# A change to a kernel

A Trainium2 kernel in raw Bass. Each change is traced through the code before it is run; then its result is given, and at the end why.

## The inputs

From the reference program:

~~~python
kernel_name = 'mk_xattn_seq_d4_seqx_r4_5f992f'
~~~

The reference program's inputs, by name, type and shape:

~~~text
x: float32 [16, 256, 256]
ctx_2048: float32 [16, 77, 512]
mask_S_fk1: float32 [256]
mask_S_fk0: float32 [256]
L0_xattn_wq: float32 [256, 256]
L0_xattn_wk: float32 [512, 64]
L0_xattn_wv: float32 [512, 64]
L0_xattn_wo: float32 [256, 256]
L0_xattn_norm_w: float32 [256]
L1_xattn_Wq: float32 [256, 1024]
L1_xattn_Wk: float32 [512, 1024]
L1_xattn_Wv: float32 [512, 1024]
L1_xattn_Wo: float32 [1024, 256]
L1_xattn_bo: float32 [256]
L1_xattn_token_indices_A: int32 [2]
L1_xattn_token_indices_B: int32 [2]
L2_xattn_Wq: float32 [256, 1024]
L2_xattn_Wk: float32 [512, 1024]
L2_xattn_Wv: float32 [512, 1024]
L2_xattn_Wo: float32 [1024, 256]
L2_xattn_bo: float32 [256]
L2_xattn_token_indices_A: int32 [2]
L2_xattn_token_indices_B: int32 [2]
L3_xattn_Wq: float32 [256, 1024]
L3_xattn_Wk: float32 [512, 1024]
L3_xattn_Wv: float32 [512, 1024]
L3_xattn_Wo: float32 [1024, 256]
L3_xattn_bo: float32 [256]
L3_xattn_token_indices_A: int32 [2]
L3_xattn_token_indices_B: int32 [2]
~~~

## The kernel

This version passes the check below.

~~~python
from contextlib import ExitStack
import concourse.bass as bass
from concourse import mybir
F32 = mybir.dt.float32
F32R = mybir.dt.float32r
I32 = mybir.dt.int32
ALU = mybir.AluOpType
ACT = mybir.ActivationFunctionType
AX = mybir.AxisListType
P = 128
LAYERS = 4
B, SQ, C = 16, 256, 256
SK, E = 77, 512
HEADS, HD = 16, 64
HD0, KVH0 = 16, 4
REP0 = HEADS // KVH0
CT, ET, QT = C // P, E // P, SQ // P
GB = 4
GROUPS = B // GB
GK, GQ = GB * SK, GB * SQ
HH = HEADS // 2
FLAT = HH * SK
HFLAT = FLAT // 2
FT = (FLAT + P - 1) // P
LAST = FLAT - (FT - 1) * P
HALVES = LAYERS * 2
UNITS = HALVES * GROUPS
ITEMS = GB * QT
MT = HEADS * HD // P
HMT = MT // 2
MATS = 2 * (LAYERS - 1)
N_G = HH * CT
N_U = GB * FT // 2
RCH = 512
EPS = 1e-5
SUPPRESS = 20.0
SCALE = HD ** -0.5
SCALE0 = HD0 ** -0.5
KV0_DMAS = KVH0 * 2 * REP0
def rows_of(t):
    return LAST if t == FT - 1 else P
def build(nc, xT, ctxT, wkv0, wkv, wheads, normw, bo, masks, tokens, outT):
    kv_dram = nc.dram_tensor("kv_dram", (UNITS, 2, P, HH * GK), F32, kind="Internal").ap()
    base_dram = nc.dram_tensor("base_dram", (UNITS, C, GQ), F32, kind="Internal").ap()
    query_dram = nc.dram_tensor("query_dram", (UNITS, C, GQ), F32, kind="Internal").ap()
    w_dram = nc.dram_tensor("w_dram", (HALVES, 2, HD, HH * C), F32, kind="Internal").ap()
    with ExitStack() as whole:
        def sb(name, shape, dt):
            return whole.enter_context(nc.sbuf_tensor(name, shape, dt))
        def sem(name):
            return whole.enter_context(nc.semaphore(name))
        ident = sb("ident", [P, P], F32)
        bo_sb = sb("bo_sb", [P, HALVES, CT], F32)
        key_is = sb("key_is", [4, LAYERS, GK], F32R)
        penalty = sb("penalty", [4, SQ], F32R)
        stored = [sem(f"stored{b}") for b in range(GB)]
        with ExitStack() as part:
            prepare(nc, part, xT, ctxT, wkv0, wkv, wheads, normw, bo, masks, tokens,
                    kv_dram, base_dram, query_dram, w_dram, ident, bo_sb, key_is, penalty, stored)
        with ExitStack() as part:
            attend(nc, part, kv_dram, base_dram, query_dram, w_dram,
                   ident, bo_sb, key_is, penalty, stored, outT)
def prepare(nc, ctx, xT, ctxT, wkv0, wkv, wheads, normw, bo, masks, tokens,
            kv_dram, base_dram, query_dram, w_dram, ident, bo_sb, key_is, penalty, stored):
    def sb(name, shape, dt):
        return ctx.enter_context(nc.sbuf_tensor(name, shape, dt))
    def sem(name):
        return ctx.enter_context(nc.semaphore(name))
    ctx_raw = sb("ctx_raw", [P, ET, B * SK], F32)
    ctx_hi = sb("ctx_hi", [P, ET, B * SK], F32R)
    ctx_lo = sb("ctx_lo", [P, ET, B * SK], F32R)
    w0_raw = sb("w0_raw", [P, ET, P], F32)
    w0_hi = sb("w0_hi", [P, ET, P], F32R)
    w0_lo = sb("w0_lo", [P, ET, P], F32R)
    w_raw = sb("w_raw", [P, ET, MT * P], F32)
    w_hi = [sb(f"w_hi{m}", [P, ET, MT * P], F32R) for m in range(2)]
    w_lo = [sb(f"w_lo{m}", [P, ET, MT * P], F32R) for m in range(2)]
    kv_hi = sb("kv_hi", [P, 2, HMT, GK], F32R)
    kv_lo = sb("kv_lo", [P, 2, HMT, GK], F32R)
    xr = sb("xr", [P, CT, RCH], F32)
    xsq = sb("xsq", [P, CT, RCH], F32)
    ms = sb("ms", [P, RCH], F32)
    root = sb("root", [P, RCH], F32)
    inv = sb("inv", [P, RCH], F32)
    corr = sb("corr", [P, RCH], F32)
    inv2 = sb("inv2", [P, RCH], F32)
    ones = sb("ones", [P, P], F32)
    kv_scale = sb("kv_scale", [P, 1], F32)
    nw = sb("nw", [P, CT], F32)
    nw2 = sb("nw2", [P, CT], F32)
    tok = sb("tok", [4, (LAYERS - 1) * 4], I32)
    tokf = sb("tokf", [4, (LAYERS - 1) * 4], F32)
    wrap = sb("wrap", [4, (LAYERS - 1) * 4], F32)
    keyno = sb("keyno", [4, SK], F32)
    rowno = sb("rowno", [4, 1], F32)
    sel = sb("sel", [4, 8], F32)
    is_a = sb("is_a", [4, SK], F32)
    is_b = sb("is_b", [4, SK], F32)
    other = sb("other", [4, SK], F32)
    mrow = sb("mrow", [4, SQ], F32)
    mhi = sb("mhi", [4, SQ], F32R)
    mlo = sb("mlo", [4, SQ], F32)
    ps = ctx.enter_context(nc.psum_tensor("proj_ps", [P, 8, 512], F32))
    small_in = sem("small_in")
    ctx_in = sem("ctx_in")
    w0_in = sem("w0_in")
    w_in = sem("w_in")
    w_copied = sem("w_copied")
    xr_in = sem("xr_in")
    xn_out = sem("xn_out")
    kv_out = [sem(f"kv_out{h}") for h in range(2)]
    consts = sem("consts")
    ctx_hi_done = sem("ctx_hi_done")
    ctx_lo_done = sem("ctx_lo_done")
    w0_hi_done = sem("w0_hi_done")
    w_hi_done = sem("w_hi_done")
    w_lo_done = sem("w_lo_done")
    squared = sem("squared")
    summed = sem("summed")
    ms_done = sem("ms_done")
    rooted = sem("rooted")
    xn_done = sem("xn_done")
    projected = sem("projected")
    kv_scaled = sem("kv_scaled")
    hi_done = sem("hi_done")
    lo_done = sem("lo_done")
    dve_step = sem("dve_step")
    x_v = xT.rearrange("(c p) q -> p c q", p=P)
    CPG = GQ // RCH
    block = ctx.enter_context(nc.Block())
    @block.gpsimd
    def _(pool):
        nc.gpsimd.memset(ones[:], 1.0).then_inc(consts, 1)
        nc.gpsimd.memset(ident[:], 0.0).then_inc(consts, 1)
        nc.gpsimd.iota(keyno[:], pattern=[[1, SK]], base=0, channel_multiplier=0,
                       allow_small_or_imprecise_dtypes=True).then_inc(consts, 1)
        nc.gpsimd.iota(rowno[:], pattern=[[0, 1]], base=0, channel_multiplier=1,
                       allow_small_or_imprecise_dtypes=True).then_inc(consts, 1)
        pool.wait_ge(consts, 4)
        nc.gpsimd.affine_select(out=ident[:], in_=ident[:], compare_op=ALU.not_equal, fill=1.0, base=0,
                                pattern=[[-1, P]], channel_multiplier=1).then_inc(consts, 1)
    @block.sync
    def _(sp):
        sp.dma_start(ctx_raw[:], ctxT.rearrange("(e p) k -> p e k", p=P)).then_inc(ctx_in, 16)
        sp.dma_start(w0_raw[:], wkv0.rearrange("(e p) n -> p e n", p=P)).then_inc(w0_in, 16)
        sp.dma_start(xr[:], x_v[:, :, 0:RCH]).then_inc(xr_in, 16)
        sp.dma_start(nw[:], normw).then_inc(small_in, 16)
        sp.dma_start(bo_sb[:].rearrange("p l c -> p (l c)"), bo).then_inc(small_in, 16)
        for r in range(4):
            sp.dma_start(mrow[r:r + 1, :], masks[r // 2:r // 2 + 1, :]).then_inc(small_in, 16)
            sp.dma_start(tok[r:r + 1, :], tokens).then_inc(small_in, 16)
        for g in range(GROUPS):
            for c in range(CT):
                sp.dma_start(base_dram[g, c * P:(c + 1) * P, :],
                             xT[c * P:(c + 1) * P, g * GQ:(g + 1) * GQ]).then_inc(stored[g], 16)
        sp.dma_start(w_dram, wheads).then_inc(w_copied, 16)
        sp.wait_ge(lo_done, GROUPS)
        for kv in range(2):
            for h in range(HEADS):
                for part, src in enumerate((kv_hi, kv_lo)):
                    r = kv * HD + (h // REP0) * HD0
                    u, s = (h // HH) * GROUPS, h % HH
                    sp.dma_start(
                        kv_dram[u:u + GROUPS, kv, part * HD:part * HD + HD0,
                                s * GK:(s + 1) * GK].rearrange("u p n -> p u n"),
                        src[r:r + HD0, 0, :, :].bitcast(F32)).then_inc(kv_out[kv], 16)
        def matrix(j, m, chunks):
            following = sp.snap((j + 1) % MATS)
            sp.wait_ge(w_lo_done, j + 1)
            sp.dma_start(w_raw[:], wkv[following].rearrange("(e p) n -> p e n", p=P)).then_inc(w_in, 16)
            with sp.Fori(0, GROUPS) as g:
                for half in range(2):
                    sp.wait_ge(lo_done, (j * GROUPS + g) * MT + (GROUPS + HMT * (half + 1)))
                    u = (j - m) * GROUPS + g + (2 + half) * GROUPS
                    for part, src in enumerate((kv_hi, kv_lo)):
                        for odd in range(2):
                            sp.dma_start(
                                kv_dram[u, m, part * HD:(part + 1) * HD, :].rearrange(
                                    "p (t s n) -> p t s n", t=HMT, s=2)[:, :, odd, :],
                                src[odd * HD:(odd + 1) * HD, half, :, :].bitcast(F32)
                            ).then_inc(kv_out[half], 16)
                if chunks:
                    n = m * GROUPS + g
                    nxt = sp.snap((n + 1) % (GROUPS * CPG))
                    group, place = sp.snap(n // CPG), sp.snap(n % CPG)
                    sp.wait_ge(xn_done, n + 1)
                    sp.dma_start(query_dram[group].rearrange("(c p) q -> p c q", p=P)[
                        :, :, bass.ds(place * RCH, RCH)], xr[:]).then_inc(xn_out, 16)
                    sp.wait_ge(xn_out, n * 16 + 16)
                    sp.dma_start(xr[:], x_v[:, :, bass.ds(nxt * RCH, RCH)]).then_inc(xr_in, 16)
        for m in range(2):
            matrix(m, m, True)
        with sp.Fori(1, LAYERS - 1) as l:
            for m in range(2):
                matrix(l * 2 + m, m, False)
        for half in range(2):
            sp.wait_ge(kv_out[half], 16 * (2 * HEADS + 4 * MATS * GROUPS))
        for g in range(GROUPS):
            sp.wait_ge(stored[g], 32)
        sp.wait_ge(xn_out, 16 * GROUPS * CPG)
        sp.wait_ge(xr_in, 16 * (GROUPS * CPG + 1))
        sp.wait_ge(w_copied, 16)
        sp.wait_ge(w_in, 16 * (MATS + 1))
    def matrices(eng, split, job):
        def matrix(j, m, chunks):
            for late in range(2):
                with eng.Fori(late * 2, late * 2 + 2) as g:
                    job(j, m, g, chunks)
                if not late:
                    split(j + 1, 1 - m)
        for m in range(2):
            matrix(m, m, True)
        with eng.Fori(1, LAYERS - 1) as l:
            for m in range(2):
                matrix(l * 2 + m, m, False)
    @block.scalar
    def _(act):
        def split(j, m):
            act.wait_ge(w_in, j * 16 + 16)
            for e in range(ET):
                last = nc.scalar.copy(w_hi[m][:, e, :], w_raw[:, e, :])
            last.then_inc(w_hi_done, 1)
        def job(j, m, g, chunks):
            n = j * GROUPS + g
            for mt in range(MT):
                if chunks and mt == 0:
                    act.wait_ge(xr_in, n * 16 + 16)
                    nc.scalar.activation(xsq[:], xr[:], ACT.Square).then_inc(squared, 1)
                if chunks and mt == 2:
                    act.wait_ge(ms_done, n + 1)
                    nc.scalar.activation(root[:], ms[:], ACT.Sqrt).then_inc(rooted, 1)
                act.wait_ge(projected, n * MT + (GROUPS + mt + 1))
                if mt % HMT == 0:
                    act.wait_ge(kv_out[mt // HMT], n * 64 + 16 * 2 * HEADS)
                dst, src = kv_hi[:, mt // HMT, mt % HMT, :], ps[:, mt % 4, 0:GK]
                if m == 0:
                    ins = nc.scalar.mul(dst, src, SCALE)
                else:
                    ins = nc.scalar.copy(dst, src)
                ins.then_inc(hi_done, 1)
        act.dma_start(w_raw[:], wkv[0].rearrange("(e p) n -> p e n", p=P)).then_inc(w_in, 16)
        act.wait_ge(w0_in, 16)
        nc.scalar.copy(w0_hi[:], w0_raw[:]).then_inc(w0_hi_done, 1)
        act.wait_ge(ctx_in, 16)
        for e in range(ET):
            nc.scalar.copy(ctx_hi[:, e, :], ctx_raw[:, e, :]).then_inc(ctx_hi_done, 1)
        split(0, 0)
        act.wait_ge(kv_scaled, 1)
        for g in range(GROUPS):
            act.wait_ge(projected, g + 1)
            nc.scalar.mul(kv_hi[:, 0, g, :], ps[:, g, 0:GK], kv_scale[:]).then_inc(hi_done, 1)
        for kv in range(2):
            act.wait_ge(kv_out[kv], 16 * 2 * HEADS)
        matrices(act, split, job)
    @block.vector
    def _(dve):
        steps = [0]
        def then_wait(ins):
            steps[0] += 1
            ins.then_inc(dve_step, 1)
            dve.wait_ge(dve_step, steps[0])
        def split(j, m):
            dve.wait_ge(w_hi_done, j + 1)
            nc.vector.tensor_tensor(w_lo[m][:], w_raw[:], w_hi[m][:].bitcast(F32),
                                    ALU.subtract).then_inc(w_lo_done, 1)
        def tile_lo(n, mt, m):
            dve.wait_ge(hi_done, n * MT + (GROUPS + mt + 1))
            dst, src = kv_lo[:, mt // HMT, mt % HMT, :], ps[:, mt % 4, 0:GK]
            hi = kv_hi[:, mt // HMT, mt % HMT, :].bitcast(F32)
            if m == 0:
                ins = nc.vector.scalar_tensor_tensor(dst, src, SCALE, hi, ALU.mult, ALU.subtract)
            else:
                ins = nc.vector.tensor_tensor(dst, src, hi, ALU.subtract)
            ins.then_inc(lo_done, 1)
        nc.vector.memset(kv_scale[0:HD, :], SCALE).then_inc(kv_scaled, 1)
        nc.vector.memset(kv_scale[HD:P, :], 1.0).then_inc(kv_scaled, 1)
        dve.wait_ge(w0_hi_done, 1)
        nc.vector.tensor_tensor(w0_lo[:], w0_raw[:], w0_hi[:].bitcast(F32), ALU.subtract)
        for e in range(ET):
            dve.wait_ge(ctx_hi_done, e + 1)
            nc.vector.tensor_tensor(ctx_lo[:, e, :], ctx_raw[:, e, :], ctx_hi[:, e, :].bitcast(F32),
                                    ALU.subtract).then_inc(ctx_lo_done, 1)
        split(0, 0)
        dve.wait_ge(kv_scaled, 2)
        for g in range(GROUPS):
            dve.wait_ge(hi_done, g + 1)
            nc.vector.scalar_tensor_tensor(kv_lo[:, 0, g, :], ps[:, g, 0:GK], kv_scale[:],
                                           kv_hi[:, 0, g, :].bitcast(F32),
                                           ALU.mult, ALU.subtract).then_inc(lo_done, 1)
        dve.wait_ge(small_in, 16 * 10)
        dve.wait_ge(consts, 5)
        then_wait(nc.vector.tensor_scalar(nw2[:], nw[:], SCALE0 / SCALE, None, ALU.mult))
        then_wait(nc.vector.tensor_scalar(sel[:, 0:1], rowno[:], 2.0, None, ALU.is_lt))
        then_wait(nc.vector.tensor_scalar(sel[:, 1:2], rowno[:], 2.0, None, ALU.is_ge))
        then_wait(nc.vector.tensor_scalar(sel[:, 4:5], rowno[:], 0.0, None, ALU.is_equal))
        then_wait(nc.vector.tensor_scalar(sel[:, 2:3], rowno[:], 2.0, sel[:, 4:5], ALU.is_equal, ALU.add))
        then_wait(nc.vector.tensor_scalar(sel[:, 3:4], sel[:, 2:3], -1.0, 1.0, ALU.mult, ALU.add))
        then_wait(nc.vector.tensor_scalar(mrow[:], mrow[:], -1.0, 1.0, ALU.mult, ALU.add))
        then_wait(nc.vector.tensor_scalar(mrow[:], mrow[:], -SUPPRESS, None, ALU.mult))
        then_wait(nc.vector.tensor_copy(mhi[:], mrow[:]))
        then_wait(nc.vector.tensor_tensor(mlo[:], mrow[:], mhi[:].bitcast(F32), ALU.subtract))
        then_wait(nc.vector.tensor_scalar(mlo[:], mlo[:], sel[:, 3:4], None, ALU.mult))
        then_wait(nc.vector.scalar_tensor_tensor(penalty[:], mhi[:].bitcast(F32), sel[:, 2:3], mlo[:],
                                                 ALU.mult, ALU.add))
        then_wait(nc.vector.tensor_copy(tokf[:], tok[:]))
        then_wait(nc.vector.tensor_scalar(wrap[:], tokf[:], 0.0, float(SK), ALU.is_lt, ALU.mult))
        then_wait(nc.vector.tensor_tensor(tokf[:], tokf[:], wrap[:], ALU.add))
        then_wait(nc.vector.memset(key_is[:, 0, :].bitcast(F32), 0.0))
        for l in range(1, LAYERS):
            k = (l - 1) * 4
            then_wait(nc.vector.tensor_scalar(is_a[:], keyno[:], tokf[:, k:k + 1], None, ALU.is_equal))
            then_wait(nc.vector.scalar_tensor_tensor(is_a[:], keyno[:], tokf[:, k + 1:k + 2], is_a[:],
                                                     ALU.is_equal, ALU.max))
            then_wait(nc.vector.tensor_scalar(is_b[:], keyno[:], tokf[:, k + 2:k + 3], None, ALU.is_equal))
            then_wait(nc.vector.scalar_tensor_tensor(is_b[:], keyno[:], tokf[:, k + 3:k + 4], is_b[:],
                                                     ALU.is_equal, ALU.max))
            then_wait(nc.vector.tensor_scalar(other[:], is_b[:], -1.0, 1.0, ALU.mult, ALU.add))
            then_wait(nc.vector.tensor_tensor(is_a[:], is_a[:], other[:], ALU.mult))
            then_wait(nc.vector.tensor_scalar(is_a[:], is_a[:], sel[:, 0:1], None, ALU.mult))
            then_wait(nc.vector.scalar_tensor_tensor(is_b[:], is_b[:], sel[:, 1:2], is_a[:], ALU.mult, ALU.add))
            for s in range(GB):
                then_wait(nc.vector.tensor_copy(key_is[:, l, s * SK:(s + 1) * SK], is_b[:]))
        before = steps[0]
        NS = 4
        def mean_square(n):
            dve.wait_ge(summed, n + 1)
            nc.vector.tensor_scalar(ms[:], ps[:, 4, 0:RCH], 1.0 / C, EPS, ALU.mult, ALU.add).then_inc(ms_done, 1)
        def norm(n):
            def step(s, ins):
                ins.then_inc(dve_step, 1)
                dve.wait_ge(dve_step, n * NS + (before + s))
            dve.wait_ge(rooted, n + 1)
            step(1, nc.vector.reciprocal(inv[:], root[:]))
            step(2, nc.vector.scalar_tensor_tensor(corr[:], inv[:], -0.5, inv[:], ALU.mult, ALU.mult))
            step(3, nc.vector.tensor_tensor(corr[:], corr[:], ms[:], ALU.mult))
            step(4, nc.vector.scalar_tensor_tensor(inv2[:], corr[:], 1.5, inv[:], ALU.add, ALU.mult))
            for c in range(CT):
                last = nc.vector.scalar_tensor_tensor(xr[:, c, :], xr[:, c, :], nw2[:, c:c + 1], inv2[:],
                                                      ALU.mult, ALU.mult)
            last.then_inc(xn_done, 1)
        def job(j, m, g, chunks):
            n = j * GROUPS + g
            for mt in range(MT):
                if chunks and mt == 1:
                    mean_square(n)
                if chunks and mt == 4:
                    norm(n)
                tile_lo(n, mt, m)
        for kv in range(2):
            dve.wait_ge(kv_out[kv], 16 * 2 * HEADS)
        matrices(dve, split, job)
    @block.tensor
    def _(pe):
        def project(out, hi, lo, cols, keys):
            passes = [(a, b) for a, b in ((hi, ctx_hi), (hi, ctx_lo), (lo, ctx_hi))]
            for e in range(ET):
                for n, (a, b) in enumerate(passes):
                    last = nc.tensor.matmul(out, a[:, e, cols], b[:, e, keys], start=(e == 0 and n == 0),
                                            stop=(e == ET - 1 and n == 2))
            return last
        def split(j, m):
            pass
        def job(j, m, g, chunks):
            n = j * GROUPS + g
            for mt in range(MT):
                if mt == 0:
                    pe.wait_ge(w_lo_done, j + 1)
                if chunks and mt == 1:
                    pe.wait_ge(squared, n + 1)
                    for c in range(CT):
                        last = nc.tensor.matmul(ps[:, 4, 0:RCH], ones[:], xsq[:, c, :], start=(c == 0),
                                                stop=(c == CT - 1))
                    last.then_inc(summed, 1)
                pe.wait_ge(lo_done, n * MT + mt + 1)
                project(ps[:, mt % 4, 0:GK], w_hi[m], w_lo[m], slice(mt * P, (mt + 1) * P),
                        bass.ds(g * GK, GK)).then_inc(projected, 1)
        pe.wait_ge(ctx_lo_done, ET)
        for g in range(GROUPS):
            project(ps[:, g, 0:GK], w0_hi, w0_lo, slice(0, P), slice(g * GK, (g + 1) * GK)).then_inc(projected, 1)
        pe.wait_ge(consts, 5)
        matrices(pe, split, job)
def attend(nc, ctx, kv_dram, base_dram, query_dram, w_dram, ident, bo_sb, key_is, penalty, stored, outT):
    def sb(name, shape, dt):
        return ctx.enter_context(nc.sbuf_tensor(name, shape, dt))
    def sem(name):
        return ctx.enter_context(nc.semaphore(name))
    wh_hi = [sb(f"wh_hi{m}", [P, HH, C], F32R) for m in range(2)]
    wh_lo = [sb(f"wh_lo{m}", [P, HH, C], F32R) for m in range(2)]
    kv = [sb(f"kv{m}", [P, HH, GK], F32R) for m in range(2)]
    g_hi = sb("g_hi", [P, CT, GB, FLAT], F32R)
    g_lo = sb("g_lo", [P, CT, GB, FLAT], F32R)
    uT = sb("uT", [P, CT, GB, FLAT], F32)
    u_hi = sb("u_hi", [P, GB, FT, C], F32R)
    u_lo = sb("u_lo", [P, GB, FT, C], F32R)
    xq = [sb(f"xq{k}", [P, CT, SQ], F32) for k in range(2)]
    x_hi = [sb(f"x_hi{k}", [P, CT, SQ], F32R) for k in range(2)]
    x_lo = [sb(f"x_lo{k}", [P, CT, SQ], F32R) for k in range(2)]
    probs = [sb(f"probs{k}", [P, FLAT], F32) for k in range(2)]
    pT_hi = sb("pT_hi", [P, FT, SQ], F32R)
    pT_lo = sb("pT_lo", [P, FT, SQ], F32R)
    base = [sb(f"base{k}", [P, CT, SQ], F32) for k in range(2)]
    res = [sb(f"res{k}", [P, CT, SQ], F32) for k in range(2)]
    neg_max = [sb(f"neg_max{k}", [P, HH], F32) for k in range(2)]
    total = [sb(f"total{k}", [P, HH], F32) for k in range(2)]
    recip = [sb(f"recip{k}", [P, HH], F32) for k in range(2)]
    idle = sb("idle", [P, 4], F32)
    scores = ctx.enter_context(nc.psum_tensor("scores", [P, 4, 512], F32))
    work = ctx.enter_context(nc.psum_tensor("work", [P, 4, 512], F32))
    kv_in = [sem(f"kv_in{m}") for m in range(2)]
    wh_in = [sem(f"wh_in{m}") for m in range(2)]
    wh_hi_done = [sem(f"wh_hi_done{m}") for m in range(2)]
    wh_split = [sem(f"wh_split{m}") for m in range(2)]
    xq_in = [sem(f"xq_in{k}") for k in range(2)]
    base_in = [sem(f"base_in{k}") for k in range(2)]
    x_hi_done = sem("x_hi_done")
    x_split = sem("x_split")
    g_made = sem("g_made")
    g_hi_done = sem("g_hi_done")
    g_lo_done = sem("g_lo_done")
    uT_made = sem("uT_made")
    uT_act = sem("uT_act")
    uT_dve = sem("uT_dve")
    u_made = sem("u_made")
    u_hi_done = sem("u_hi_done")
    u_lo_done = sem("u_lo_done")
    scored = sem("scored")
    maxed = sem("maxed")
    exped = sem("exped")
    totalled = sem("totalled")
    recips = sem("recips")
    normed = sem("normed")
    turned = sem("turned")
    pT_hi_done = sem("pT_hi_done")
    pT_lo_done = sem("pT_lo_done")
    attended = sem("attended")
    res_done = sem("res_done")
    zeroed = sem("zeroed")
    block = ctx.enter_context(nc.Block())
    LATE = UNITS - GROUPS
    LAST_UNIT = UNITS - 1
    VALUES_AFTER = (2, 4, 6)
    G_PARTS = (range(0, 6), range(6, 11), range(11, N_G))
    def g_at(j):
        h, c = j // CT, j % CT
        return (slice(None), c, slice(None), slice(h * SK, (h + 1) * SK))
    def u_pair(s):
        b, t = s % GB, s // GB * 2
        if t == FT - 1:
            bs = slice(2 * b, 2 * b + 2)
            return [(2 * b, t), (2 * b + 1, t)], LAST, (slice(0, LAST), bs, t, slice(None))
        return [(b, t), (b, t + 1)], P, (slice(None), b, slice(t, t + 2), slice(None))
    def bank(j):
        return (j + 2) % 4
    def by_batch(ap):
        return ap.rearrange("p (b k) -> p b k", b=GB)
    @block.sync
    def _(sp):
        def load_kv(v, m, rows):
            for part in range(2):
                sp.dma_start(kv[m][part * HD:part * HD + rows, :, :].bitcast(F32),
                             kv_dram[v, m, part * HD:part * HD + rows, :].rearrange(
                                 "p (h n) -> p h n", h=HH)).then_inc(kv_in[m], 16)
        def load_weights(lh, m):
            for part in range(2):
                sp.dma_start(wh_lo[m][part * HD:(part + 1) * HD, :, :].bitcast(F32),
                             w_dram[lh, m].rearrange("p (h n) -> p h n", h=HH)).then_inc(wh_in[m], 16)
        def cols(b):
            return slice(b * SQ, (b + 1) * SQ)
        def load_queries(src, b):
            sp.dma_start(xq[b % 2][:], query_dram[src].rearrange("(c p) q -> p c q", p=P)[:, :, cols(b)]
                         ).then_inc(xq_in[b % 2], 16)
        base_rows = base_dram.rearrange("u c q -> (u c) q")
        def load_base(first_row, b):
            sp.dma_start(base[b % 2][:], base_rows[bass.ds(first_row, C), :].rearrange("(c p) q -> p c q", p=P)[:, :, cols(b)]
                         ).then_inc(base_in[b % 2], 16)
        def store(u, b, late):
            sp.wait_ge(res_done, u * GB + (b + 3))
            if late is None:
                for dst in (base_dram, query_dram):
                    sp.dma_start(dst[u + GROUPS].rearrange("(c p) q -> p c q", p=P)[:, :, cols(b)],
                                 res[b % 2][:]).then_inc(stored[b], 16)
            else:
                for c in range(CT):
                    sp.dma_start(outT[c * P:(c + 1) * P, bass.ds(late * GQ + b * SQ, SQ)],
                                 res[b % 2][:, c, :]).then_inc(stored[b], 16)
        def unit(u, src, next_src, next_rows, weights=None, late=None):
            stored_before = sp.snap(u * 32 + 32)
            base_row = sp.snap(u * C)
            if next_rows:
                sp.wait_ge(g_made, u * N_G + N_G)
                load_kv(u + 1, 0, next_rows)
            if weights is not None:
                load_weights(weights, 0)
            for b in range(2, GB):
                sp.wait_ge(x_split, u * GB + (b - 1))
                sp.wait_ge(stored[b], stored_before)
                load_queries(src, b)
            if next_rows:
                sp.wait_ge(uT_made, u * N_G + N_G)
                load_kv(u + 1, 1, next_rows)
            if weights is not None:
                load_weights(weights, 1)
            for b in range(2):
                sp.wait_ge(res_done, u * GB + (b + 1))
                sp.wait_ge(stored[b], stored_before)
                load_base(base_row, b)
            for b in range(2):
                if next_rows:
                    sp.wait_ge(x_split, u * GB + (b + 3))
                    sp.wait_ge(stored[b], stored_before)
                    load_queries(next_src, b)
                store(u, b, late)
                load_base(base_row, b + 2)
            for b in range(2, GB):
                store(u, b, late)
        sp.wait_ge(zeroed, 2)
        load_kv(0, 0, HD0)
        load_weights(0, 0)
        load_queries(0, 0)
        load_queries(0, 1)
        load_kv(0, 1, HD0)
        load_weights(0, 1)
        def layer(l, rows, next_rows, last=False):
            first, G3 = l * (2 * GROUPS), GROUPS - 1
            with sp.Fori(0, G3) as g:
                unit(first + g, first + g, first + (g + 1), rows)
            unit(first + G3, first + G3, first, rows, weights=l * 2 + 1)
            second = first + GROUPS
            with sp.Fori(0, G3) as g:
                unit(second + g, first + g, first + (g + 1), rows, late=g if last else None)
            if last:
                unit(second + G3, first + G3, None, 0, late=G3)
            else:
                unit(second + G3, first + G3, first + 2 * GROUPS, next_rows, weights=l * 2 + 2)
        layer(0, HD0, HD)
        with sp.Fori(1, LAYERS - 1) as l:
            layer(l, HD, HD)
        layer(LAYERS - 1, HD, 0, last=True)
        for b in range(GB):
            sp.wait_ge(stored[b], (UNITS + 1) * 32)
    def in_turn(eng, unit):
        with eng.Fori(0, HALVES - 1) as lh:
            with eng.Fori(0, GROUPS - 1) as g:
                unit(lh * GROUPS + g, lh, False)
            unit(lh * GROUPS + (GROUPS - 1), lh, True)
        with eng.Fori(0, GROUPS - 1) as g:
            unit(g + LATE, HALVES - 1, False)
        unit(LAST_UNIT, HALVES - 1, False)
    @block.scalar
    def _(act):
        def weights_hi(lh, m):
            act.wait_ge(wh_in[m], lh * 32 + 32)
            nc.scalar.copy(wh_hi[m][:], wh_lo[m][:].bitcast(F32)).then_inc(wh_hi_done[m], 1)
        def queries_hi(v, b):
            k = b % 2
            act.wait_ge(xq_in[k], v * 32 + 16 * (b // 2 + 1))
            if v is not FIRST or b > 1:
                act.wait_ge(scored, v * ITEMS + 2 * (b - 1))
            nc.scalar.copy(x_hi[k][:], xq[k][:]).then_inc(x_hi_done, 1)
        def tiles_hi(v, js):
            for j in js:
                act.wait_ge(g_made, v * N_G + (j + 1))
                nc.scalar.copy(g_hi[g_at(j)], by_batch(scores[:, j % 4, 0:GK])).then_inc(g_hi_done, 1)
        def tiles_uT(u, js):
            for j in js:
                act.wait_ge(uT_made, u * N_G + (j + 1))
                nc.scalar.copy(uT[g_at(j)], by_batch(work[:, bank(j), 0:GK])).then_inc(uT_act, 1)
        def exponents(u, i):
            act.wait_ge(maxed, u * ITEMS + (i + 1))
            act.wait_ge(turned, u * ITEMS + (i + 1))
            k = i % 2
            for h in range(HH):
                last = nc.scalar.activation(
                    probs[k][:, h * SK:(h + 1) * SK],
                    scores[:, 2 * k + h // 4, (h % 4) * SK:(h % 4 + 1) * SK],
                    ACT.Exp, bias=neg_max[k][:, h:h + 1])
            last.then_inc(exped, 1)
        def turned_hi(u, i):
            act.wait_ge(turned, u * ITEMS + (i + 3))
            q = slice(i % QT * P, (i % QT + 1) * P)
            nc.scalar.copy(pT_hi[:, 0:FT - 1, q], work[:, 0, :].rearrange("p (t q) -> p t q", q=P))
            nc.scalar.copy(pT_hi[0:LAST, FT - 1, q], work[0:LAST, 1, 0:P]).then_inc(pT_hi_done, 1)
        def unit(u, lh, weights):
            exponents(u, 0)
            tiles_uT(u, range(0, N_G // 2, 2))
            exponents(u, 1)
            queries_hi(u, 2)
            tiles_uT(u, range(N_G // 2, N_G, 2))
            for s in range(N_U):
                _, r, at = u_pair(s)
                act.wait_ge(u_made, u * N_U + (s + 1))
                nc.scalar.copy(u_hi[at], work[0:r, bank(s), :].rearrange("p (a n) -> p a n", a=2)).then_inc(u_hi_done, 1)
            for i in range(ITEMS):
                if i in VALUES_AFTER:
                    if i + 2 < ITEMS:
                        exponents(u, i + 2)
                    if i == 2:
                        queries_hi(u, 3)
                    elif u is not LAST_UNIT:
                        queries_hi(u + 1, i // 2 - 2)
                    if weights and i in (2, 4):
                        weights_hi(lh + 1, i // 2 - 1)
                    if i == 6 and u is not LAST_UNIT:
                        tiles_hi(u + 1, G_PARTS[0])
                    turned_hi(u, i)
                else:
                    if i == ITEMS - 1 and u is not LAST_UNIT:
                        tiles_hi(u + 1, G_PARTS[1])
                    turned_hi(u, i)
                    if i + 2 < ITEMS:
                        exponents(u, i + 2)
            if u is not LAST_UNIT:
                tiles_hi(u + 1, G_PARTS[2])
        act.wait_ge(zeroed, 3)
        nc.scalar.activation(idle[:, 3:4], idle[:, 2:3], ACT.Exp).then_inc(exped, 2)
        FIRST = 0
        weights_hi(0, 0)
        for b in range(2):
            queries_hi(FIRST, b)
        tiles_hi(0, range(N_G))
        weights_hi(0, 1)
        in_turn(act, unit)
    @block.vector
    def _(dve):
        def tiles_lo(v, js):
            for j in js:
                dve.wait_ge(g_hi_done, v * N_G + (j + 1))
                nc.vector.tensor_tensor(g_lo[g_at(j)], by_batch(scores[:, j % 4, 0:GK]),
                                        g_hi[g_at(j)].bitcast(F32), ALU.subtract).then_inc(g_lo_done, 1)
        def tiles_uT(u, js):
            for j in js:
                dve.wait_ge(uT_made, u * N_G + (j + 1))
                nc.vector.tensor_copy(uT[g_at(j)], by_batch(work[:, bank(j), 0:GK])).then_inc(uT_dve, 1)
        def maxima(u, i):
            k = i % 2
            dve.wait_ge(scored, u * ITEMS + (i + 1))
            nc.vector.tensor_reduce(neg_max[k][:].rearrange("p (a h) -> p a h", a=2),
                                    scores[:, 2 * k:2 * k + 2, 0:HFLAT].rearrange("p a (h n) -> p a h n", n=SK),
                                    AX.X, ALU.max, negate=True).then_inc(maxed, 1)
        def totals(u, i):
            k = i % 2
            dve.wait_ge(exped, u * ITEMS + (i + 3))
            nc.vector.tensor_reduce(total[k][:], probs[k][:].rearrange("p (h n) -> p h n", n=SK),
                                    AX.X, ALU.add).then_inc(totalled, 1)
            dve.wait_ge(totalled, u * ITEMS + (i + 1))
            nc.vector.reciprocal(recip[k][:], total[k][:]).then_inc(recips, 1)
        def turned_lo(u, i):
            dve.wait_ge(pT_hi_done, u * ITEMS + (i + 1))
            q = slice(i % QT * P, (i % QT + 1) * P)
            nc.vector.tensor_tensor(pT_lo[:, 0:FT - 1, q], work[:, 0, :].rearrange("p (t q) -> p t q", q=P),
                                    pT_hi[:, 0:FT - 1, q].bitcast(F32), ALU.subtract)
            nc.vector.tensor_tensor(pT_lo[0:LAST, FT - 1, q], work[0:LAST, 1, 0:P],
                                    pT_hi[0:LAST, FT - 1, q].bitcast(F32), ALU.subtract).then_inc(pT_lo_done, 1)
        def result(u, lh, b):
            k = b % 2
            dve.wait_ge(attended, u * GB + (b + 1))
            dve.wait_ge(base_in[k], u * 32 + 16 * (b // 2 + 1))
            dve.wait_ge(stored[(b + 2) % GB], u * 32 + 32 * (1 + b // 2))
            for c in range(CT):
                last = nc.vector.scalar_tensor_tensor(
                    res[k][:, c, :], work[:, 2 + k, c * SQ:(c + 1) * SQ], bo_sb[:, lh, c:c + 1],
                    base[k][:, c, :], ALU.add, ALU.add)
            last.then_inc(res_done, 1)
        def split_lo(lh, m):
            dve.wait_ge(wh_hi_done[m], lh + 1)
            nc.vector.tensor_tensor(wh_lo[m][:], wh_lo[m][:].bitcast(F32), wh_hi[m][:].bitcast(F32),
                                    ALU.subtract).then_inc(wh_split[m], 1)
        def unit(u, lh, weights):
            maxima(u, 0)
            maxima(u, 1)
            tiles_uT(u, range(1, N_G // 2, 2))
            totals(u, 0)
            maxima(u, 2)
            tiles_uT(u, range(N_G // 2 + 1, N_G, 2))
            totals(u, 1)
            for s in range(N_U):
                _, r, at = u_pair(s)
                dve.wait_ge(u_hi_done, u * N_U + (s + 1))
                nc.vector.tensor_tensor(u_lo[at], work[0:r, bank(s), :].rearrange("p (a n) -> p a n", a=2),
                                        u_hi[at].bitcast(F32), ALU.subtract).then_inc(u_lo_done, 1)
            for i in range(ITEMS):
                if 0 < i and i + 2 < ITEMS:
                    maxima(u, i + 2)
                if i == 1:
                    totals(u, 2)
                if i in VALUES_AFTER:
                    totals(u, i + 1)
                    if i + 2 < ITEMS:
                        totals(u, i + 2)
                    if i == 6 and u is not LAST_UNIT:
                        tiles_lo(u + 1, G_PARTS[0])
                    result(u, lh, i // 2 - 1)
                if i == ITEMS - 1 and u is not LAST_UNIT:
                    tiles_lo(u + 1, G_PARTS[1])
                turned_lo(u, i)
                if weights and i in (3, 5):
                    split_lo(lh + 1, i // 2 - 1)
            if u is not LAST_UNIT:
                tiles_lo(u + 1, G_PARTS[2])
            result(u, lh, GB - 1)
        for m in range(2):
            nc.vector.memset(kv[m][:].bitcast(F32), 0.0).then_inc(zeroed, 1)
        nc.vector.memset(idle[:, 0:1], 0.0).then_inc(pT_lo_done, 1)
        nc.vector.memset(idle[:, 1:2], 0.0).then_inc(res_done, 2)
        nc.vector.memset(idle[:, 2:3], 0.0).then_inc(zeroed, 1)
        split_lo(0, 0)
        tiles_lo(0, range(N_G))
        split_lo(0, 1)
        in_turn(dve, unit)
    @block.gpsimd
    def _(pool):
        def queries_lo(v, b):
            k = b % 2
            pool.wait_ge(x_hi_done, v * GB + (b + 1))
            nc.gpsimd.tensor_tensor(x_lo[k][:], xq[k][:], x_hi[k][:].bitcast(F32), ALU.subtract).then_inc(x_split, 1)
        def unit(u):
            for i in range(ITEMS):
                k = i % 2
                pool.wait_ge(recips, u * ITEMS + (i + 1))
                p3 = probs[k][:].rearrange("p (h n) -> p h n", n=SK)
                nc.gpsimd.tensor_tensor(p3, p3, recip[k][:].unsqueeze(2).to_broadcast((P, HH, SK)),
                                        ALU.mult).then_inc(normed, 1)
                if i in (0, 3):
                    queries_lo(u, i // 2 + 2)
                if i in (5, 7) and u is not LAST_UNIT:
                    queries_lo(u + 1, i // 2 - 2)
        for b in range(2):
            queries_lo(0, b)
        with pool.Fori(0, LAST_UNIT) as u:
            unit(u)
        unit(LAST_UNIT)
    @block.tensor
    def _(pe):
        def products(out, m, h, c):
            for n, w in enumerate((wh_hi, wh_lo)):
                last = nc.tensor.matmul(out, w[m][:, h, c * P:(c + 1) * P], kv[m][:, h, :],
                                        start=(n == 0), stop=(n == 1))
            return last
        def make_g(v, lh, js):
            for j in js:
                if j == 0:
                    pe.wait_ge(kv_in[0], v * 32 + 32)
                    pe.wait_ge(wh_split[0], lh + 1)
                if v is not FIRST and j in (0, 2):
                    pe.wait_ge(exped, v * ITEMS + (1 + j // 2))
                if j >= 4:
                    pe.wait_ge(g_lo_done, v * N_G + (j - 3))
                products(scores[:, j % 4, 0:GK], 0, j // CT, j % CT).then_inc(g_made, 1)
        def make_uT(u, lh, js):
            for j in js:
                if j == 0:
                    pe.wait_ge(kv_in[1], u * 32 + 32)
                    pe.wait_ge(wh_split[1], lh + 1)
                    pe.wait_ge(res_done, u * GB + 1)
                if j == 1:
                    pe.wait_ge(res_done, u * GB + 2)
                if j == 2:
                    pe.wait_ge(pT_lo_done, u * ITEMS + 1)
                if j >= 4:
                    pe.wait_ge(uT_dve if j % 2 else uT_act, u * (N_G // 2) + (j - 4) // 2 + 1)
                products(work[:, bank(j), 0:GK], 1, j // CT, j % CT).then_inc(uT_made, 1)
        def make_u(u):
            for s in range(N_U):
                tiles, r, _ = u_pair(s)
                if s < 4:
                    pe.wait_ge(uT_dve if s % 2 else uT_act, u * (N_G // 2) + (N_G - 4 + s) // 2 + 1)
                else:
                    pe.wait_ge(u_lo_done, u * N_U + (s - 3))
                for k, (b, t) in enumerate(tiles):
                    for c in range(CT):
                        last = nc.tensor.transpose(work[0:r, bank(s), (k * CT + c) * P:(k * CT + c + 1) * P],
                                                   uT[:, c, b, t * P:t * P + r], ident[:])
                last.then_inc(u_made, 1)
        def score(u, lh, i):
            b, q, k = i // QT, slice(i % QT * P, (i % QT + 1) * P), i % 2
            if i == 0:
                pe.wait_ge(g_lo_done, u * N_G + N_G)
            pe.wait_ge(x_split, u * GB + (b + 1))
            pe.wait_ge(exped, u * ITEMS + (i + 1))
            x = (x_hi[b % 2], x_lo[b % 2])
            out = [scores[:, 2 * k + a, 0:HFLAT] for a in range(2)]
            for c in range(CT):
                for n, (xp, gp) in enumerate(((x[0], g_hi), (x[0], g_lo), (x[1], g_hi))):
                    for a in range(2):
                        nc.tensor.matmul(out[a], xp[:, c, q], gp[:, c, b, a * HFLAT:(a + 1) * HFLAT],
                                         start=(c == 0 and n == 0), stop=False)
            for a in range(2):
                last = nc.tensor.matmul(out[a], penalty[:, q], key_is[:, lh // 2, :], start=False, stop=True)
            last.then_inc(scored, 1)
        def turn(u, i):
            if i == 0:
                pe.wait_ge(u_lo_done, u * N_U + (N_U - 2))
            pe.wait_ge(normed, u * ITEMS + (i + 1))
            pe.wait_ge(pT_lo_done, u * ITEMS + (i + 1))
            for t in range(FT):
                n = rows_of(t)
                out = work[:, 0, t * P:(t + 1) * P] if t < FT - 1 else work[0:n, 1, 0:P]
                last = nc.tensor.transpose(out, probs[i % 2][:, t * P:t * P + n], ident[:])
            last.then_inc(turned, 1)
        def attend_values(u, b):
            if b == 0:
                pe.wait_ge(u_lo_done, u * N_U + N_U)
            pe.wait_ge(pT_lo_done, u * ITEMS + (2 * b + 3))
            pe.wait_ge(res_done, u * GB + (b + 1))
            for c in range(CT):
                for t in range(FT):
                    r = rows_of(t)
                    for n, (up, pp) in enumerate(((u_hi, pT_hi), (u_hi, pT_lo), (u_lo, pT_hi))):
                        last = nc.tensor.matmul(work[:, 2 + b % 2, c * SQ:(c + 1) * SQ],
                                                up[0:r, b, t, c * P:(c + 1) * P], pp[0:r, t, :],
                                                start=(t == 0 and n == 0), stop=(t == FT - 1 and n == 2))
            last.then_inc(attended, 1)
        def unit(u, lh, weights):
            score(u, lh, 0)
            score(u, lh, 1)
            make_uT(u, lh, range(N_G // 2))
            score(u, lh, 2)
            make_uT(u, lh, range(N_G // 2, N_G))
            make_u(u)
            nxt = lh + 1 if weights else lh
            for i in range(ITEMS):
                if 0 < i and i + 2 < ITEMS:
                    score(u, lh, i + 2)
                if i + 2 >= ITEMS and u is not LAST_UNIT:
                    make_g(u + 1, nxt, G_PARTS[i + 2 - ITEMS])
                if i in VALUES_AFTER:
                    attend_values(u, i // 2 - 1)
                turn(u, i)
            if u is not LAST_UNIT:
                make_g(u + 1, nxt, G_PARTS[2])
            attend_values(u, GB - 1)
        nc.tensor.transpose(work[:, 0, 0:P], ident[:], ident[:]).then_inc(turned, 2)
        FIRST = 0
        make_g(FIRST, 0, range(N_G))
        in_turn(pe, unit)
def kernel(**inputs):
    import numpy as np
    import concourse.bacc as bacc
    from concourse.bass_utils import run_bass_kernel_spmd
    a = {k: np.asarray(v) for k, v in inputs.items()}
    L = [f"L{l}_xattn_" for l in range(LAYERS)]
    def heads_first(w, d):
        out = np.zeros((2, HD, HH, C), np.float32)
        out[:, :d] = w.reshape(2, HH, d, C).transpose(0, 2, 1, 3)
        return out.reshape(2, HD, HH * C)
    wheads = np.zeros((HALVES, 2, HD, HH * C), np.float32)
    bo = np.zeros((P, HALVES, CT), np.float32)
    for l in range(LAYERS):
        q, o, d = ("wq", "wo", HD0) if l == 0 else ("Wq", "Wo", HD)
        wheads[2 * l:2 * l + 2, 0] = heads_first(a[L[l] + q].T, d)
        wheads[2 * l:2 * l + 2, 1] = heads_first(a[L[l] + o], d)
        if l:
            bo[:, 2 * l, :] = a[L[l] + "bo"].reshape(CT, P).T
    arrays = {
        "xT": a["x"].reshape(B * SQ, C).T,
        "ctxT": a["ctx_2048"].reshape(B * SK, E).T,
        "wkv0": np.concatenate([a[L[0] + "wk"], a[L[0] + "wv"]], axis=1),
        "wkv": np.stack([a[L[l] + w] for l in range(1, LAYERS) for w in ("Wk", "Wv")]),
        "wheads": wheads,
        "normw": a[L[0] + "norm_w"].reshape(CT, P).T,
        "bo": bo.reshape(P, HALVES * CT),
        "masks": np.stack([a["mask_S_fk1"], a["mask_S_fk0"]]),
        "tokens": np.concatenate([a[L[l] + f"token_indices_{s}"] for l in range(1, LAYERS) for s in "AB"])[None, :],
    }
    arrays = {k: np.ascontiguousarray(v) for k, v in arrays.items()}
    nc = bacc.Bacc("TRN2", target_bir_lowering=False, num_devices=1)
    aps = {k: nc.dram_tensor(k, v.shape, mybir.dt.from_np(v.dtype), kind="ExternalInput").ap()
           for k, v in arrays.items()}
    outT = nc.dram_tensor("outT", (C, B * SQ), F32, kind="ExternalOutput").ap()
    build(nc, outT=outT, **aps)
    r = run_bass_kernel_spmd(nc, [arrays], core_ids=[0])
    return np.ascontiguousarray(r.results[0]["outT"].T).reshape(B, SQ, C)
~~~

## The check

Each version is built for the chip and then run in the instruction-level simulator with its race detector on. The run must end, and the outputs must be finite and agree with the reference within bounds. A version can fail by a data race, a semaphore race, a deadlock, NaN or inf, wrong values, a read of memory that it has not written, or a refusal by the build. The simulator fills memory that was never written with NaN and refuses most reads of bytes that still belong to an earlier tile. The race detector takes semaphore waits and drains, with what follows from them, as order. Queue order serves between TensorE's matmuls and transposes, except in the row-tile case below; on another engine it does not order a compute instruction's write after an earlier compute instruction's read, whatever the distance. It also counts as data races, when nothing orders them, two engines on one PSUM bank and 32-partition quadrant, reads included; two matmuls from different row tiles of one tiling mode into one bank and quadrant; and two Pool instructions in which different Q7 cores both read or both write the same 16 partitions, the cores being counted from each operand's start partition. A wait on an engine's compute instruction covers its earlier compute instructions. Most reads of SBUF or PSUM bytes last written under another tensor's name are refused, padding included.

## Change 1, to the kernel above

~~~diff
--- before.py
+++ after.py
@@ -395,14 +395,14 @@
     xq = [sb(f"xq{k}", [P, CT, SQ], F32) for k in range(2)]
     x_hi = [sb(f"x_hi{k}", [P, CT, SQ], F32R) for k in range(2)]
     x_lo = [sb(f"x_lo{k}", [P, CT, SQ], F32R) for k in range(2)]
-    probs = [sb(f"probs{k}", [P, FLAT], F32) for k in range(2)]
+    probs = [sb(f"probs{k}", [P, FLAT], F32) for k in range(3)]
     pT_hi = sb("pT_hi", [P, FT, SQ], F32R)
     pT_lo = sb("pT_lo", [P, FT, SQ], F32R)
     base = [sb(f"base{k}", [P, CT, SQ], F32) for k in range(2)]
     res = [sb(f"res{k}", [P, CT, SQ], F32) for k in range(2)]
     neg_max = [sb(f"neg_max{k}", [P, HH], F32) for k in range(2)]
-    total = [sb(f"total{k}", [P, HH], F32) for k in range(2)]
-    recip = [sb(f"recip{k}", [P, HH], F32) for k in range(2)]
+    total = [sb(f"total{k}", [P, HH], F32) for k in range(3)]
+    recip = [sb(f"recip{k}", [P, HH], F32) for k in range(3)]
     idle = sb("idle", [P, 4], F32)
     scores = ctx.enter_context(nc.psum_tensor("scores", [P, 4, 512], F32))
     work = ctx.enter_context(nc.psum_tensor("work", [P, 4, 512], F32))
@@ -439,7 +439,7 @@
     LATE = UNITS - GROUPS
     LAST_UNIT = UNITS - 1
     VALUES_AFTER = (2, 4, 6)
-    G_PARTS = (range(0, 6), range(6, 11), range(11, N_G))
+    G_PARTS = (range(0, 2), range(2, 9), range(9, N_G))
     def g_at(j):
         h, c = j // CT, j % CT
         return (slice(None), c, slice(None), slice(h * SK, (h + 1) * SK))
@@ -486,15 +486,15 @@
         def unit(u, src, next_src, next_rows, weights=None, late=None):
             stored_before = sp.snap(u * 32 + 32)
             base_row = sp.snap(u * C)
+            for b in range(2, GB):
+                sp.wait_ge(x_split, u * GB + (b - 1))
+                sp.wait_ge(stored[b], stored_before)
+                load_queries(src, b)
             if next_rows:
                 sp.wait_ge(g_made, u * N_G + N_G)
                 load_kv(u + 1, 0, next_rows)
             if weights is not None:
                 load_weights(weights, 0)
-            for b in range(2, GB):
-                sp.wait_ge(x_split, u * GB + (b - 1))
-                sp.wait_ge(stored[b], stored_before)
-                load_queries(src, b)
             if next_rows:
                 sp.wait_ge(uT_made, u * N_G + N_G)
                 load_kv(u + 1, 1, next_rows)
@@ -567,11 +567,12 @@
                 nc.scalar.copy(uT[g_at(j)], by_batch(work[:, bank(j), 0:GK])).then_inc(uT_act, 1)
         def exponents(u, i):
             act.wait_ge(maxed, u * ITEMS + (i + 1))
-            act.wait_ge(turned, u * ITEMS + (i + 1))
+            if i != 2:
+                act.wait_ge(turned, u * ITEMS + (i + 1 if i < 2 else i))
             k = i % 2
             for h in range(HH):
                 last = nc.scalar.activation(
-                    probs[k][:, h * SK:(h + 1) * SK],
+                    probs[i % 3][:, h * SK:(h + 1) * SK],
                     scores[:, 2 * k + h // 4, (h % 4) * SK:(h % 4 + 1) * SK],
                     ACT.Exp, bias=neg_max[k][:, h:h + 1])
             last.then_inc(exped, 1)
@@ -638,7 +639,7 @@
                                     scores[:, 2 * k:2 * k + 2, 0:HFLAT].rearrange("p a (h n) -> p a h n", n=SK),
                                     AX.X, ALU.max, negate=True).then_inc(maxed, 1)
         def totals(u, i):
-            k = i % 2
+            k = i % 3
             dve.wait_ge(exped, u * ITEMS + (i + 3))
             nc.vector.tensor_reduce(total[k][:], probs[k][:].rearrange("p (h n) -> p h n", n=SK),
                                     AX.X, ALU.add).then_inc(totalled, 1)
@@ -715,7 +716,7 @@
             nc.gpsimd.tensor_tensor(x_lo[k][:], xq[k][:], x_hi[k][:].bitcast(F32), ALU.subtract).then_inc(x_split, 1)
         def unit(u):
             for i in range(ITEMS):
-                k = i % 2
+                k = i % 3
                 pool.wait_ge(recips, u * ITEMS + (i + 1))
                 p3 = probs[k][:].rearrange("p (h n) -> p h n", n=SK)
                 nc.gpsimd.tensor_tensor(p3, p3, recip[k][:].unsqueeze(2).to_broadcast((P, HH, SK)),
@@ -795,7 +796,7 @@
             for t in range(FT):
                 n = rows_of(t)
                 out = work[:, 0, t * P:(t + 1) * P] if t < FT - 1 else work[0:n, 1, 0:P]
-                last = nc.tensor.transpose(out, probs[i % 2][:, t * P:t * P + n], ident[:])
+                last = nc.tensor.transpose(out, probs[i % 3][:, t * P:t * P + n], ident[:])
             last.then_inc(turned, 1)
         def attend_values(u, b):
             if b == 0:
~~~

### Trace

**Step 1. Hunks.**
- `probs`, `total`, `recip` grow from 2 to 3 buffers. `neg_max` stays at 2.
- `G_PARTS` becomes 0..1, 2..8, 9..15. It touches `scores` banks j % 4, `g_made`, `g_hi_done`, `g_lo_done`.
- Sync `unit`: the loads of queries b=2,3 move before the `g_made` wait, the load into `kv[0]` and the weight load into `wh_lo[0]`.
- `exponents`: no `turned` wait at i=2, value i at i≥3, i+1 at i<2; output is `probs[i % 3]`.
- `totals`, Pool `unit`, `turn`: index i % 3.

**Step 2. Space.** Bytes per partition in `attend`: wh 32768, kv 19712, g_hi+g_lo+uT 59136, u_hi+u_lo 40960, xq+x_hi+x_lo 12288, probs 7392, pT 10240, base+res 8192, statistics and idle 272. That is 190960. The outer tensors add 512+64+4928+1024 = 6528, giving 197488. The Trainium skill's SBUF page gives about 208 KiB usable, 212992 bytes. More than 15 KB remains.

**Step 3. Does every writer of `probs` wait for its last reader?** `turned` starts at 2, so a wait for 8u+n leaves n-2 turns of unit u finished.
- i=0 writes probs[0]. The last user was item 6 of unit u-1 (6 % 3 = 0). The wait is 8u+1 = 2+8(u-1)+7, so turns 0..6 are done. Exact.
- i=1 writes probs[1], last used by item 7. The wait 8u+2 covers turn 7.
- i=2 writes probs[2], last used by item 5 of u-1. No wait stands here, but ACT already passed 8u+1 at i=0, which covers turn 5.
- i=3 writes probs[0], wait 8u+3: turn(u,0) done. i=5 waits 8u+5: turn 2 done. i=7 writes probs[1], wait 8u+7: turns 0..4 done, and item 4 was the user.
For u=0, waits 1 and 2 are met by the initial transpose with `then_inc(turned, 2)`. The unit boundary, where 8 is not a multiple of 3, is handled because the index restarts at the same place for all four engines.

**Step 4. Do the other readers of `probs` finish too?** The reduce in `totals` is followed by `dve.wait_ge(totalled, ...)`, then `recips`, then Pool's multiply after `recips`, `normed`, then PE's `turn` after `normed`. So the turn covers the DVE read and the Pool read and write.

**Step 5. `total` and `recip`.** `totals(u, i)` waits `exped` 8u+i+3, which with offset 2 means exponents i is done. That exponent followed turn i-3, hence Pool's read of recip[i % 3] and the reciprocal's read of total[i % 3]. At i=2 the old user is item 5 of u-1, covered by the wait at i=0. At i=0 and 1 it is items 6 and 7, covered by 8u+1 and 8u+2. DVE write after DVE read is thus ordered by semaphores, not queue order.

**Step 6. `neg_max` has only two buffers while probs run further ahead: can `maxima` overwrite a bias in use?** `maxima(u, i)` waits for scored i. `score(u, i)` waits `exped` 8u+i+1, which is i-1 finished exponents, 0..i-2. Item i-2 was the reader of neg_max[i % 2]. The same wait frees scores banks 2k and 2k+1. At i=2 the value 8u+3 means exponents 0 is done. The bound does not depend on the removed wait.

**Step 7. Did the removed wait protect anything in `work` or `pT`?** `turned_hi` has its own `turned` wait at 8u+i+3, which covers turn i. `tiles_uT` and the u copies wait on `uT_made` and `u_made`. `exponents` reads only scores and neg_max, guarded by `maxed`. Nothing leans on the old value.

**Step 8. New g parts: banks.** At i=6 PE makes j=0,1 in banks 0,1 after `exped` 8(u+1)+1, which is exponents 6 of u; item 6 used banks 0,1. At i=7 j=2 waits 8(u+1)+2, exponents 7, for banks 2,3; j=3 follows in PE order. j=4 needs `g_lo_done` for j=0, j=8 for j=4, j=9 for j=5, j=15 for j=11. Every reuse of a bank follows the DVE subtraction, which followed the ACT copy. The g_hi overwrite for j=0 follows `g_made`, issued after `score(u, 7)` at PE i=5; the tensor-engine page states that matmuls complete in program order.

**Step 9. Can the new parts block each other?** Order at i=6: PE makes g0,g1, `attend_values(2)`, turn 6; ACT copies g0,g1, then turned_hi(6); DVE runs totals(7), lo 0,1, result(2), turned_lo(6). ACT's exponents(7) was issued at i=5, so totals(7) can pass. At i=7 PE makes g2..g8: g4,g5 need lo 0,1, already ahead in DVE; g6 needs lo 2, for which DVE must pass turned_lo(6). That needs turn 6, issued before g2. ACT reaches g2 after turned_hi(6). result(2) needs attended 3, also issued before turn 6. Then turn 7 needs turned_lo(6) and Pool item 7, both reachable. ACT and DVE handle 2..8 before turned 7, matching PE; 9..15 follow turn 7 on all three. No cycle.

**Step 10. Does an earlier `exponents` create a wait cycle?** Its wait is lower than before at i≥2 and unchanged at i=0,1, with the ACT order unchanged, so it can only pass sooner.

**Step 11. Sync move: xq overwritten early?** The load of b=2 into xq[0] still waits `x_split` 4u+1, Pool's subtraction for (u,0), which followed the ACT copy. b=3 waits 4u+2. Both readers of xq are covered, and the earlier load on `xq_in` was consumed, so the two DMAs sharing one semaphore are not in flight together. `stored[b]` at 32u+32 is kept and covers the query_dram row.

**Step 12. Sync move: can it stall the kv load?** For u=0, `x_split` 1 and 2 come from Pool's opening calls, fed by loads issued already. For later u, `x_split` 4u+2 comes at Pool item 7 of u-1, after `recips` 7, and needs queries_hi(u,1) at ACT i=6. Its query load was issued in sync's previous unit. stored[2], stored[3] need stores issued at that unit's end. None needs kv for u+1. The kv[0] load, still after `g_made` 16u+16, feeds make_g(u+1) at i=6. The weight load stays behind the same `g_made` wait, and its consumer at ACT i=2 comes later than anything sync now waits for.

**Step 13. Operands and first writes.** probs[2] gets all 8×77 = 616 columns from exponents(2) before its reduce; the last transpose reads 512..615. total[2] and recip[2] are written before use. Pool operands are SBUF and start at partition 0, so the Q7 cores line up.

**Step 14. Weighing.** No open fault remains. The riskiest access is the probs[2] write at i=2 with no wait of its own; ACT's earlier `turned` wait at i=0, value 8u+1, closes it over turn 5 of the previous unit. The next riskiest is probs[0] at i=0, closed with no margin by the same line. The forecast is that the check passes.

Verdict before the run: it passes the check (chance of passing: 93 in 100).

### Result

The version passed the check.

## Why change 1 passed

A near version failed with a data race:

~~~text
RaceCondition: Single-core race (core 0)
WRITE(recip0) without proper synchronization with prior op READ(recip0) which is Pool instruction #16, but this WRITE is only synchronized with Pool instructions through #15.
Prior Instruction I-6586 :  PL TensorTensor wait:S[recips]>=R[Pool_tmp_6583] out=[dt.float32@probs2_set:[[616, 128], [1, 616]]] in=[dt.float32@probs2_set:[[616, 128], [1, 616]], dt.float32@recip0_set:[[8, 128], [1, 8], [0, 77]]] op=AluOpType.mult  update:S[normed]++1
Current Instruction I-5680 : DVE Reciprocal wait:S[totalled]>=R[DVE_tmp_5658] out=[dt.float32@recip0_set:[[8, 128], [1, 8]]] in=[dt.float32@total0_set:[[8, 128], [1, 8]]]  update:S[recips]++1
~~~

From that version to this one:

~~~diff
--- before.py
+++ after.py
@@ -402,6 +402,6 @@
     res = [sb(f"res{k}", [P, CT, SQ], F32) for k in range(2)]
     neg_max = [sb(f"neg_max{k}", [P, HH], F32) for k in range(2)]
-    total = [sb(f"total{k}", [P, HH], F32) for k in range(2)]
-    recip = [sb(f"recip{k}", [P, HH], F32) for k in range(2)]
+    total = [sb(f"total{k}", [P, HH], F32) for k in range(3)]
+    recip = [sb(f"recip{k}", [P, HH], F32) for k in range(3)]
     idle = sb("idle", [P, 4], F32)
     scores = ctx.enter_context(nc.psum_tensor("scores", [P, 4, 512], F32))
@@ -640,7 +640,7 @@
                                     AX.X, ALU.max, negate=True).then_inc(maxed, 1)
         def totals(u, i):
-            k = i % 2
+            k = i % 3
             dve.wait_ge(exped, u * ITEMS + (i + 3))
-            nc.vector.tensor_reduce(total[k][:], probs[i % 3][:].rearrange("p (h n) -> p h n", n=SK),
+            nc.vector.tensor_reduce(total[k][:], probs[k][:].rearrange("p (h n) -> p h n", n=SK),
                                     AX.X, ALU.add).then_inc(totalled, 1)
             dve.wait_ge(totalled, u * ITEMS + (i + 1))
@@ -717,7 +717,7 @@
         def unit(u):
             for i in range(ITEMS):
-                k = i % 2
+                k = i % 3
                 pool.wait_ge(recips, u * ITEMS + (i + 1))
-                p3 = probs[i % 3][:].rearrange("p (h n) -> p h n", n=SK)
+                p3 = probs[k][:].rearrange("p (h n) -> p h n", n=SK)
                 nc.gpsimd.tensor_tensor(p3, p3, recip[k][:].unsqueeze(2).to_broadcast((P, HH, SK)),
                                         ALU.mult).then_inc(normed, 1)
~~~

For items 4 and 6, which ACT issues ahead of `turned_hi`, `exponents` can now start item i once turn i-3 is done, one turn earlier than before; for items 0 and 1 the wait is unchanged. Everything the item writes must therefore be free by then.

The easiest place to break is the Pool multiply's read of `recip`. The near version rotated `probs` by `i % 3` but `recip` by `i % 2`. In its message the Pool read takes `probs2` with `recip0`; only item 2 has 2 % 3 = 2 and an even index. The next write of `recip0` is item 4's. `totals(u, 4)` waits `exped` at 8u+7, so exponents 4 is done, and that waited `turned` at 8u+4, which covers turns 0 and 1 only. Pool's item 2 was unordered, hence synchronization one Pool instruction short.

Here `k = i % 3` in `totals` and Pool sends item 4 to `recip1`, last read for item 1. Turn 1 followed `normed` for item 1, so the read is over. In the passing kernel, `exponents` 4 waited for 8u+5, which covers turn 2, so two buffers sufficed.

The deciding rule comes from the code's semaphore values, the check and the message: a compute write needs a wait chain from an earlier read of the same bytes on another engine. `neg_max` can stay at two because `score` waits for exponents i-2.

On a chip. No chip run of this version is shown, and a pass in the simulator leaves that open.

The trace in hindsight. The forecast was right. Step 5 decided it: exponents i follows turn i-3, "hence Pool's read of recip[i % 3]" is over, with items 5, 6 and 7 covered across the unit boundary. Step 6 closed the pair left at two buffers. The space sum of 197488 bytes, the `turned` and `exped` offsets of 2 and the `g_lo_done` gaps recount correctly. The pass supports, in the simulator, the shorter `turned` wait, the new `G_PARTS` and the sync reordering, in which the trace found no cycle. No step rested on left-out lines.

To carry over. When a wait is loosened because one buffer set gains a copy, check every other buffer whose reuse that wait protected, small statistics included: derive the newest finished item from the semaphore values and compare it with each buffer's own rotation.
